# Edge-window classification split between ScalarE and VectorE, plus rescheduled row statistics and state splitting in the last layer

A Trainium2 kernel in raw Bass, reviewed for correctness before it was run.

## The reference

~~~python
import numpy as np
import jax
import jax.numpy as jnp
def _softmax(x, axis=-1):
    return jax.nn.softmax(x, axis=axis)
def _gelu(x):
    return jax.nn.gelu(x, approximate=True)
def _silu(x):
    return jax.nn.silu(x)
def _sigmoid(x):
    return jax.nn.sigmoid(x)
def _layernorm(x, axis=-1, eps=1e-05):
    m = jnp.mean(x, axis=axis, keepdims=True)
    v = jnp.var(x, axis=axis, keepdims=True)
    return (x - m) / jnp.sqrt(v + eps)
def _scatter_add(tgt, idx, src, axis=0):
    return tgt.at[idx].add(src)
def _segment_sum(src, seg, n):
    return jax.ops.segment_sum(src, seg, n)
kernel_name = 'mk_gnn_resnorm_d1_gnn_r32_bd027d'
def setup_inputs(seed: int=0):
    np.random.seed(seed)
    _w = jnp.asarray
    def _rec_inputs():
        import jax
        import jax.numpy as jnp
        _gk = jax.random.key(seed)
        x = -0.000202 + 1 * jax.random.normal(jax.random.fold_in(_gk, 1), (50000, 128), jnp.float32)
        _s = jax.random.randint(jax.random.fold_in(_gk, 2), (12500,), 0, 50000, jnp.int32)
        _d = jax.random.randint(jax.random.fold_in(_gk, 3), (12500,), 0, 50000, jnp.int32)
        _loop = jnp.arange(50000, dtype=jnp.int32)
        src = jnp.concatenate([_s, _d, _loop])
        dst = jnp.concatenate([_d, _s, _loop])
        _o = jnp.argsort(dst, stable=True)
        src = src[_o]
        dst = dst[_o]
        return (x, src, dst)
    x, src, dst = _rec_inputs()
    def _L0_gnn_setup():
        import jax, jax.numpy as jnp
        import numpy as np
        NUM_LAYERS = 4
        HIDDEN = 128
        N_NODES = 50000
        N_EDGES = 25000
        def _gru_cell(inp, h, w_ih, w_hh, b_ih, b_hh):
            gi = inp @ w_ih.T + b_ih
            gh = h @ w_hh.T + b_hh
            i_r, i_z, i_n = jnp.split(gi, 3, axis=-1)
            h_r, h_z, h_n = jnp.split(gh, 3, axis=-1)
            r = jax.nn.sigmoid(i_r + h_r)
            z = jax.nn.sigmoid(i_z + h_z)
            n = jnp.tanh(i_n + r * h_n)
            return (1.0 - z) * n + z * h
        key = jax.random.key(seed)
        ks = jax.random.split(key, 8)
        s = 1.0 / np.sqrt(HIDDEN)
        node_embed = jax.random.normal(ks[0], (N_NODES, HIDDEN), dtype=jnp.float32)
        edge_index = jax.random.randint(ks[1], (2, N_EDGES), 0, N_NODES, dtype=jnp.int64)
        weight = jax.random.normal(ks[2], (NUM_LAYERS, HIDDEN, HIDDEN), dtype=jnp.float32) * s
        w_ih = jax.random.normal(ks[3], (3 * HIDDEN, HIDDEN), dtype=jnp.float32) * s
        w_hh = jax.random.normal(ks[4], (3 * HIDDEN, HIDDEN), dtype=jnp.float32) * s
        b_ih = jax.random.normal(ks[5], (3 * HIDDEN,), dtype=jnp.float32) * s
        b_hh = jax.random.normal(ks[6], (3 * HIDDEN,), dtype=jnp.float32) * s
        return {'node_embed': node_embed, 'edge_index': edge_index, 'weight': weight, 'w_ih': w_ih, 'w_hh': w_hh, 'b_ih': b_ih, 'b_hh': b_hh}
    _L0_gnn_all = _L0_gnn_setup()
    _L0_gnn_in = {k: v for k, v in _L0_gnn_all.items() if k in ('weight', 'w_ih', 'w_hh', 'b_ih', 'b_hh')}
    del _L0_gnn_all
    return {'x': x, 'src': src, 'dst': dst, 'L0_gnn_weight': _L0_gnn_in['weight'], 'L0_gnn_w_ih': _L0_gnn_in['w_ih'], 'L0_gnn_w_hh': _L0_gnn_in['w_hh'], 'L0_gnn_b_ih': _L0_gnn_in['b_ih'], 'L0_gnn_b_hh': _L0_gnn_in['b_hh']}
def reference(x, src, dst, L0_gnn_weight, L0_gnn_w_ih, L0_gnn_w_hh, L0_gnn_b_ih, L0_gnn_b_hh):
    import jax
    import jax.numpy as jnp
    def _L0_gnn_ref(node_embed, edge_index, weight, w_ih, w_hh, b_ih, b_hh):
        import jax, jax.numpy as jnp
        import numpy as np
        NUM_LAYERS = 4
        HIDDEN = 128
        N_NODES = 50000
        N_EDGES = 25000
        def _gru_cell(inp, h, w_ih, w_hh, b_ih, b_hh):
            gi = inp @ w_ih.T + b_ih
            gh = h @ w_hh.T + b_hh
            i_r, i_z, i_n = jnp.split(gi, 3, axis=-1)
            h_r, h_z, h_n = jnp.split(gh, 3, axis=-1)
            r = jax.nn.sigmoid(i_r + h_r)
            z = jax.nn.sigmoid(i_z + h_z)
            n = jnp.tanh(i_n + r * h_n)
            return (1.0 - z) * n + z * h
        src = edge_index[0]
        dst = edge_index[1]
        n_nodes = node_embed.shape[0]
        x = node_embed
        for l in range(NUM_LAYERS):
            m = x @ weight[l]
            agg = jax.ops.segment_sum(m[src], dst, num_segments=n_nodes)
            x = _gru_cell(agg, x, w_ih, w_hh, b_ih, b_hh)
        return x + node_embed
    edge_index = jnp.stack([src, dst])
    x = _layernorm(x + _L0_gnn_ref(x, edge_index, L0_gnn_weight, L0_gnn_w_ih, L0_gnn_w_hh, L0_gnn_b_ih, L0_gnn_b_hh), axis=-1)
    return x
_drawn_inputs = setup_inputs
def setup_inputs(seed=0):
    import zlib
    import numpy as np
    out = dict(_drawn_inputs(seed))
    spreads = {}
    factors = {}
    for name, (base, spread) in spreads.items():
        noise = np.random.default_rng([zlib.crc32(name.encode()), seed]).standard_normal(out[name].shape)
        drawn = base * np.exp(spread * noise) if base else spread * noise
        out[name] = jnp.asarray(drawn.astype(out[name].dtype))
    for name, factor in factors.items():
        out[name] = (out[name] * factor).astype(out[name].dtype)
    return out
~~~

## The kernel before

This version passed the check below.

Parts that the change does not touch are left out, as marked.

~~~python
from contextlib import ExitStack
import concourse.bass as bass
from concourse import mybir
F32 = mybir.dt.float32
F32R = mybir.dt.float32r
I32 = mybir.dt.int32
U8 = mybir.dt.uint8
ALU = mybir.AluOpType
ACT = mybir.ActivationFunctionType
P = 128
BANK = 512
D = 128
ROWS = 125
SIXTEENTHS = 112
RPP = 4
BLK = ROWS * RPP
CP = ROWS
COLS = RPP * CP
SP = ROWS + 1
HPITCH = COLS + 2
PARTS = (slice(0, SIXTEENTHS), slice(SIXTEENTHS, ROWS))
SPANS = ((0, 42), (42, 84), (84, SP))
TILES = len(SPANS)
WIDTHS = tuple(RPP * (min(hi, ROWS) - lo) for lo, hi in SPANS)
FROM = tuple(RPP * lo for lo, hi in SPANS)
SELW = RPP * SP
CAP = TILES * P
HALF = COLS // 2
RING = 5
UNROLL = 10
CHUNK = 120
EC = 600
FINE = 24
MF = EC // FINE
WROWS = 14
WIN = FINE * WROWS
ROUNDS = 15
SLOTS = 8 * ROUNDS
def live(r):
    return max(0, 160 - 28 * r), WIN - 19 * r
EPS = 1e-5
ROWLAG = 2
OUTLAG = 9
PRE = 3
LATE = 2
RAMP = 4
UNSPLIT = 10
AWAKE = 18, 1, 1, 2
WARMING = 9, 24, 6
V_ONEHOT = 4
V_ROWS = V_ONEHOT + 4
V_BIAS = V_ROWS + 5 + 1
V_WEIGHTS = V_BIAS + 1
V_EDGES = V_WEIGHTS + 3
V_COUNTED = V_EDGES + 4
V_SCALED = V_COUNTED + 2
V_KEYS = V_SCALED + 2
V_SRC = V_KEYS + 2 * ROUNDS - 1 + 3
V_SLOTS = V_SRC + 2
V_IDX = V_SLOTS + 1
V_CHECKS = V_IDX + 2
V_TABLES = V_CHECKS + 1
V_FLAG = V_TABLES + 1
def build(nc, x, src, dst, weight, w_ih, w_hh, b_ih, b_hh, out):
    N = x.shape[0]
    E = src.shape[0]
    L = weight.shape[0]
    NB = N // BLK
    GROUPS = NB // UNROLL
    TURNS = NB // RING
    EP = E // EC
    NCH = E // CHUNK
    NF = E // FINE
    assert TILES * FROM[1] == SELW and NB * BLK == N and GROUPS * UNROLL == NB and EP * EC == E and NCH * CHUNK == E and NB <= P and EP <= P
    assert WIN >= FINE + max(WIDTHS) + P + 1
    edge_sum = nc.dram_tensor("edge_sum", [N, D], F32, kind="Internal").ap()
    states = [x] + [nc.dram_tensor(f"state_{l}", [N, D], F32, kind="Internal").ap() for l in range(1, L)]
    columns = [None] + [nc.dram_tensor(f"columns_{l}", [NB, P, COLS], F32, kind="Internal").ap() for l in range(1, L)]
# ... lines 79 to 84 left out
    with ctx:
        def sb(name, shape, dt=F32):
            return ctx.enter_context(nc.sbuf_tensor(name, shape, dt))
        def ps(name, cols):
            return ctx.enter_context(nc.psum_tensor(name, [P, cols], F32))
        def sem(name):
            return ctx.enter_context(nc.semaphore(name))
# ... lines 92 to 95 left out
        range_start = sb("range_start", [P, TILES])
        start_row = sb("start_row", [P, TILES * NB])
        cand = sb("cand", [P, MF + 1])
        whh_hi = sb("whh_hi", [P, 3 * D], F32R)
        whh_lo = sb("whh_lo", [P, 3 * D], F32R)
        wf_hi = sb("wf_hi", [P, L, 3 * D], F32R)
        wf_lo = sb("wf_lo", [P, L, 3 * D], F32R)
        bih = sb("bih", [P, 3])
        bhh = sb("bhh", [P, 3])
        bsum = sb("bsum", [P, 3])
        stat = sb("stat", [P, 16])
        sums = sb("sums", [P, 16])
        chunk_i = sb("chunk_i", [P, TILES], I32)
        edge_dl = sb("edge_dl", [P, TILES, NB])
        edge_src = sb("edge_src", [P, NB + RING + 2, TILES], I32)
        idx = sb("idx", [P, RING, TILES], I32)
        gate = sb("gate", [P, 1])
        checks = sb("checks", [P, 1])
        flag_i = sb("flag_i", [1, 1], I32)
        words = [2 * EC + 1 + TILES * (3 * WIN + 1) + 2 * TILES * NB + 7 * CAP + (2 * L + 9) * D +
                 3 * CHUNK + (3 + RPP) * D]
        sel8_mem = sb("sel8", [P, max(NB * SELW, 4 * words[0])], U8)
        sel8 = sel8_mem[:, 0:NB * SELW].rearrange("p (b c) -> p b c", c=SELW)
        taken = [0]
        def early(cols, dt=F32):
# ... lines 121 to 275 left out
        s_y = sem("residual_added")
        s_bn = sem("row_stats")
        s_mv = sem("row_moments")
        s_eps = sem("variance_plus_eps")
        s_rstd = sem("rstd_made")
        s_nmr = sem("shift_made")
        s_olast = sem("last_rows_ready_by_vector")
        s_ohalf = sem("half_of_last_block_rows_copied_by_vector")
        s_zero = sem("gather_buffers_cleared")
        s_idx = [sem(f"block_indices_copied_{u}") for u in range(RING)]
        s_clear = sem("sums_cleared")
        s_flag = sem("checks_added_up")
        s_count = sem("valid_edges_counted")
        s_sum0 = sem("edge_sum_cleared")
        s_eld = [sem(f"edge_rows_loaded_{l}") for l in range(L)]
        s_ego = [sem(f"edge_rows_gathered_{l}") for l in range(L)]
        s_ediag = sem("destinations_on_diagonal")
        s_ebc = sem("destinations_broadcast")
        s_esum = sem("edge_row_summed")
        s_ev = sem("edge_row_vector_steps")
        s_esc = sem("edge_row_scattered")
        s_agld = sem("edge_sums_loaded")
        block = ctx.enter_context(nc.Block())
        def blocks(eng, step):
            for u in range(UNROLL):
                step(0, u, u == 0, False)
# ... lines 302 to 304 left out
            for u in range(UNROLL):
                step(GROUPS - 1, u, False, u == UNROLL - 1)
        def after(i, u, k=1):
            i, u = i + (u + k) // UNROLL, (u + k) % UNROLL
            return UNROLL * i + u, u, i
# ... lines 310 to 326 left out
        def ends(tile):
            return tile == TILES - 1
        def of_first(tile, parts, whole, l):
            return (whole, l * NB + 1) if ends(tile) else (parts, (TILES - 1) * l + tile + 1)
        def turn(i, u):
            return UNROLL // RING * i + u // RING
        def half_done(i, u, at):
            if u % RING != at % RING:
                return None
# ... lines 336 to 339 left out
            return slice(hu, hu + RING), turn(hi, hu)
        def exists(i, u, k):
            return not isinstance(i, int) or UNROLL * i + u + k < NB
        def exists_before(i, u, k):
            return not isinstance(i, int) or UNROLL * i + u >= k
        def one_by_one(eng, step):
# ... lines 346 to 349 left out
        def _(sp):
# ... lines 351 to 386 left out
            def fast_path():
                for l in range(L):
# ... lines 389 to 398 left out
                    def step(i, u, first, last):
# ... lines 400 to 413 left out
                        elif exists_before(i, u, ROWLAG) and exists(i, u, RING - ROWLAG):
                            sp.wait_ge(s_y, b - ROWLAG + 1)
                            sp.nop(nofuse=True)
                            load_x(b - ROWLAG + RING, u - ROWLAG)
# ... lines 418 to 444 left out
            def general_path():
# ... lines 446 to 476 left out
                sp.wait_ge(s_store[0], 32 * NB * L)
            sp.wait_ge(s_v, V_FLAG)
            flag = sp.value_load(flag_i[0:1, 0:1])
            with sp.If(flag == 0):
# ... lines 481 to 484 left out
        def _(pool):
            nc.gpsimd.memset(dst_i[:, EC:EC + 1], N).then_inc(s_const, 1)
            nc.gpsimd.memset(ones[:, :], 1.0).then_inc(s_const, 1)
            nc.gpsimd.memset(ident[:, :], 0.0).then_inc(s_zero, 1)
            nc.gpsimd.iota(node_of_col[:, :], [[FROM[1], TILES], [1, RPP], [RPP, SP // TILES]], base=0, channel_multiplier=0,
                           allow_small_or_imprecise_dtypes=True).then_inc(s_const, 1)
            nc.gpsimd.iota(start_row[:, :].rearrange("p (j b) -> p j b", j=TILES), [[FROM[1], TILES], [BLK, NB]], base=0,
                           channel_multiplier=0, allow_small_or_imprecise_dtypes=True).then_inc(s_const, 1)
            nc.gpsimd.iota(range_start[:, :], [[FROM[1], TILES]], base=0, channel_multiplier=BLK,
                           allow_small_or_imprecise_dtypes=True).then_inc(s_const, 1)
            nc.gpsimd.iota(cand[:, MF:MF + 1], [[0, 1]], base=0, channel_multiplier=MF,
                           allow_small_or_imprecise_dtypes=True).then_inc(s_const, 1)
            pool.wait_ge(s_zero, 1)
            nc.gpsimd.affine_select(out=ident[:, :], in_=ident[:, :], compare_op=ALU.not_equal, fill=1.0, base=0,
                                    pattern=[[-1, P]], channel_multiplier=1).then_inc(s_const, 1)
            nc.gpsimd.memset(win_dst[:, :, WIN:WIN + 1], N).then_inc(s_zero, 1)
            nc.gpsimd.memset(gath[:, :, :, :], 0.0).then_inc(s_zero, 1)
            nc.gpsimd.memset(mhalf[:, :, :], -0.5).then_inc(s_zero, 1)
            nc.gpsimd.memset(zeros[:, :], 0.0).then_inc(s_zero, 1)
            for parts in (h_hi, h_lo):
                pads = parts[:, :].bitcast(F32).rearrange("p (r c) -> p r c", c=HPITCH)[:, :, COLS:HPITCH]
                nc.gpsimd.memset(pads, 0.0).then_inc(s_zero, 1)
            nc.gpsimd.memset(before[:, :], 1.0).then_inc(s_zero, 1)
            pool.wait_ge(s_zero, 8)
            nc.gpsimd.affine_select(out=before[:, :], in_=before[:, :], compare_op=ALU.is_gt, fill=0.0, base=0,
                                    pattern=[[-1, CHUNK]], channel_multiplier=1).then_inc(s_zero, 1)
            nc.gpsimd.memset(keys[:, :].rearrange("p (j c) -> p j c", c=P)[:, :, SLOTS:P], 0.0).then_inc(s_keys, 1)
            pool.wait_ge(s_v, V_ROWS)
            for arr, win, arrived in ((dst, win_dst, s_win), (src, win_src, s_winsrc)):
                for j in range(TILES):
                    pool.indirect_dma_start(
                        out=win[0:NB, j, 0:WIN], out_offset=None, in_=arr.rearrange("(r j) -> r j", j=FINE),
                        in_offset=bass.IndirectOffsetOnAxis(ap=chunk_i[0:NB, j:j + 1], axis=0),
                        bounds_check=NF - WROWS, oob_is_err=False).then_inc(arrived, 16)
            pool.wait_ge(s_v, V_COUNTED)
            nc.gpsimd.tensor_tensor(sums[0:NB, 9:10], sums[0:NB, 4:5], sums[0:NB, 5:6], ALU.add).then_inc(s_count, 1)
            pool.wait_ge(s_count, 1)
            nc.gpsimd.tensor_tensor(sums[0:NB, 10:11], sums[0:NB, 9:10], sums[0:NB, 6:7], ALU.add).then_inc(s_count, 1)
            pool.wait_ge(s_full, L)
            pool.wait_ge(s_v, V_SCALED)
            for l, whole in enumerate((rg, zg, narg, diff)):
                nc.gpsimd.tensor_tensor(wf_lo[:, l, :], whole[:, 0:3 * D], wf_hi[:, l, :].bitcast(F32),
                                        ALU.subtract).then_inc(s_wlo, 1)
            last_node = pool.to_reg(N - 1)
            def split_h(l, b, u, behind=None, whole=False, ready=1):
                cols = slice(0, COLS if whole or not halved(l) else HALF)
                pool.wait_ge(s_hhi, l * NB + b + ready)
                if behind is not None:
                    pool.wait_ge(s_e, behind)
                nc.gpsimd.tensor_tensor(part_of(h_lo, u)[:, cols], hT[:, u % RING, cols], part_of(h_hi, u)[:, cols].bitcast(F32),
                                        ALU.subtract).then_inc(s_hlo, 1)
            def root(s, k):
                pool.wait_ge(s_eps, k + 1)
                nc.gpsimd.tensor_tensor(rstd[:, s, :], veps[:, s, :], mhalf[:, 0:s.stop - s.start, :],
                                        ALU.pow).then_inc(s_rstd, 1)
            def gather(l, b, u, t, used):
                g = l * NB + b
                if used:
                    pl, pb = (l - 1, NB - RING + b) if isinstance(b, int) and b < RING else (l, b - RING)
                    if unsplit(pl, pb):
                        pool.wait_ge(s_pA, pl * NB + pb + 1)
                    else:
                        pool.wait_ge(s_glo, split_blocks(pl, pb) + 1)
                if isinstance(b, int) and b < RING and l == 0:
                    pool.wait_ge(s_v, V_IDX)
                else:
                    pool.wait_ge(s_idx[u % RING], 16 * (TURNS * l + t))
# ... lines 552 to 558 left out
            for c in range(PRE):
                split_h(0, c, c, None, True)
            for c in range(RING):
                gather(0, c, c, 0, False)
            def fast_path():
                for l in range(L):
                    def step(i, u, first, last):
                        b = UNROLL * i + u
                        if first and l:
                            for v in range(RING):
                                pool.wait_ge(s_store[v], 32 * TURNS * l)
                            for c in range(RING - 1 if l == L - 1 else RING):
                                gather(l, c, c, 0, True)
                        coming = on_from(l, i, u, PRE)
                        if coming:
                            split_h(*coming[:3], l * NB + b if exists_before(i, u, 1) else None)
                        half = half_done(i, u, RING + ROWLAG + 1) if l == L - 1 else None
                        if half:
                            root(*half)
                        if l == L - 1 and opening(i) and u < RING + 2:
                            gather(l, u + RING - 1, u + RING - 1, (u + RING - 1) // RING, True)
                        if exists(i, u, RING) and not (l == L - 1 and opening(i) and u < RING + 1):
                            gather(l, b + RING, u, turn(i, u) + 1, True)
                    blocks(pool, step)
                    if l == L - 1:
                        root(slice(RING, UNROLL - LATE), TURNS - 1)
                        root(slice(UNROLL - LATE, UNROLL), TURNS)
            def general_path():
                for l in range(L):
# ... lines 588 to 607 left out
                    one_by_one(pool, one)
            pool.wait_ge(s_v, V_FLAG)
            flag = pool.value_load(flag_i[0:1, 0:1])
            with pool.If(flag == 0):
# ... lines 612 to 615 left out
        def _(pe):
            pe.wait_ge(s_const, 7)
            pe.wait_ge(s_v, V_ONEHOT)
            for j in range(TILES):
                last = nc.tensor.matmul(pA[0:NB, j * (MF + 1):(j + 1) * (MF + 1)], onehot[0:EP, j * NB:(j + 1) * NB],
# ... lines 621 to 636 left out
            def turn_h(g, u, loaded, loads, start):
# ... lines 638 to 642 left out
                last.then_inc(s_pH, 1)
            pe.wait_ge(s_v, V_WEIGHTS)
            pe.wait_ge(s_full, L)
            for c in range(PRE):
# ... lines 647 to 651 left out
            pe.wait_ge(s_hhi, PRE)
            pe.wait_ge(s_v, V_KEYS + 2 * WARMING[0])
            keep_busy(WARMING[1])
            pe.wait_ge(s_v, V_SRC)
            for j in range(TILES):
                last = nc.tensor.transpose(pA[:, BANK + j * NB:BANK + (j + 1) * NB],
                                           slot_src[0:NB, j * P:(j + 1) * P], ident[0:NB, 0:NB])
            last.then_inc(s_tab, 1)
            pe.wait_ge(s_v, V_SLOTS)
            for j in range(TILES):
                last = nc.tensor.transpose(pA[:, j * NB:(j + 1) * NB], slot_dl[0:NB, j * P:(j + 1) * P], ident[0:NB, 0:NB])
            last.then_inc(s_tab, 1)
            pe.wait_ge(s_v, V_CHECKS)
            pe.wait_ge(s_wfc, L)
            pe.wait_ge(s_wlo, L)
# ... lines 667 to 685 left out
            def product(l, u, bank, c, sides, begins=True, ends=True):
# ... lines 687 to 695 left out
                return last
            def r_on_state(l, b, u, start, halves, ready=1):
                g = l * NB + b
                pe.wait_ge(s_hlo, g + ready)
                if halves:
                    pe.wait_ge(s_hlov, g + 1 - NB)
# ... lines 702 to 723 left out
            def r_on_sums(l, b, u):
# ... lines 725 to 727 left out
                nc.tensor.matmul(bank, wf_lo[:, l, 0:D], a_hi[:, u % RING, :], start=False, stop=False)
                pe.wait_ge(s_alo, l * NB + b + 1)
                nc.tensor.matmul(bank, wf_hi[:, l, 0:D], a_lo[:, u % RING, :], start=False, stop=True).then_inc(s_R, 1)
            def n_on_sums(l, b, u, reused):
# ... lines 732 to 739 left out
            def turn_last(l):
# ... lines 741 to 747 left out
                last.then_inc(s_pO, 1)
            def turn_back(l, b, u, start, added=None):
                g = l * NB + b
                pe.wait_ge(s_new, g + 1)
                if l == L - 1:
                    if start:
                        pe.wait_ge(s_o, l * NB)
                    elif added is not None:
                        pe.wait_ge(s_y, added)
                else:
                    at_least(s_o, g, start and l == 0)
# ... lines 759 to 804 left out
            def general_path():
                for l in range(L):
# ... lines 807 to 834 left out
                    one_by_one(pe, one)
            pe.wait_ge(s_v, V_FLAG)
            flag = pe.value_load(flag_i[0:1, 0:1])
            with pe.If(flag == 0):
                fast_path()
            with pe.Else():
                general_path()
        @block.scalar
        def _(act):
            act.wait_ge(s_const, 7)
            nc.scalar.activation(gate[:, :], ones[:, 0:1], ACT.Sigmoid)
            nc.scalar.copy(ident_r[:, :], ident[:, :]).then_inc(s_identr, 1)
            act.wait_ge(s_wt, 1)
            nc.scalar.copy(wT[:, :, :].rearrange("p l d -> p (l d)"), pH[:, 0:L * D]).then_inc(s_wtc, 1)
            nc.scalar.copy(wihT[:, :], pO[:, 0:3 * D]).then_inc(s_wtc, 1)
            nc.scalar.copy(whh_hi[:, :], pR[:, 0:3 * D]).then_inc(s_wtc, 1)
            for l, bank in enumerate((pZ, pHN, pIN, pH)):
                act.wait_ge(s_wf, l + 1)
                nc.scalar.copy(wf_hi[:, l, :], bank[:, 0:3 * D]).then_inc(s_wfc, 1)
                nc.scalar.copy((rg, zg, narg, diff)[l][:, 0:3 * D], bank[:, 0:3 * D]).then_inc(s_full, 1)
            def copy_turned(g, u):
                act.wait_ge(s_pH, g + 1)
                nc.scalar.copy(hT[:, u % RING, :], pH[:, 0:COLS]).then_inc(s_hT, 1)
                nc.scalar.copy(part_of(h_hi, u), pH[:, 0:COLS]).then_inc(s_hhi, 1)
            copy_turned(0, 0)
            act.wait_ge(s_v, V_KEYS)
            nc.scalar.copy(tmp_c[0:NB, :, 0:live(0)[0]], tmp_a[0:NB, :, 0:live(0)[0]]).then_inc(s_ahead, 1)
            for c in range(1, PRE):
                copy_turned(c, c)
# ... lines 864 to 885 left out
            def r_gate(l, b, u, start):
# ... lines 887 to 889 left out
                act.wait_ge(s_R, g + 1)
                nc.scalar.activation(rg[:, :], pR[:, 0:COLS], ACT.Sigmoid, bias=bsum[:, 0:1]).then_inc(s_r, 1)
            def n_gate(l, b, u):
                act.wait_ge(s_t2, l * NB + b + 1)
                nc.scalar.activation(n_bank(u), narg[:, :], ACT.Tanh, bias=bih[:, 2:3]).then_inc(s_n, 1)
            def z_gate(l, b, u):
                act.wait_ge(s_Z, l * NB + b + 1)
                nc.scalar.activation(pZ[:, 0:COLS], pZ[:, 0:COLS], ACT.Sigmoid, bias=bsum[:, 1:2]).then_inc(s_z, 1)
            def rows_out(l, b, u, stored):
                act.wait_ge(s_pO, l * NB + b + 1)
# ... lines 900 to 994 left out
            def general_path():
                act.wait_ge(s_hlo, PRE)
                for l in range(L):
# ... lines 998 to 1008 left out
                    one_by_one(act, one)
            act.wait_ge(s_v, V_FLAG)
            flag = act.value_load(flag_i[0:1, 0:1])
            with act.If(flag == 0):
# ... lines 1013 to 1016 left out
        def _(dve):
            steps = [0]
            def done(ins):
                steps[0] += 1
                ins.then_inc(s_v, 1)
                dve.wait_ge(s_v, steps[0])
            v = nc.vector
            n_ = slice(0, NB)
# ... lines 1025 to 1050 left out
            done(v.tensor_scalar(wide_c[0:EP, :], wide_a[0:EP, :], 1.0, None, ALU.is_equal, ALU.add,
                                 accum_out=sums[0:EP, 2:3]))
            dve.wait_ge(s_w, 5 * 16)
            done(v.tensor_tensor(bsum[:, :], bih[:, :], bhh[:, :], ALU.add))
            assert steps[0] == V_BIAS
            dve.wait_ge(s_wtc, 3)
            done(v.tensor_tensor(whh_lo[:, :], pR[:, 0:3 * D], whh_hi[:, :].bitcast(F32), ALU.subtract))
            assert steps[0] == V_WEIGHTS
            e_ = slice(0, EP)
            done(v.tensor_tensor(checks[e_, :], sums[e_, 0:1], sums[e_, 1:2], ALU.subtract))
            done(v.scalar_tensor_tensor(checks[e_, :], checks[e_, :], float(EC), sums[e_, 2:3], ALU.add, ALU.subtract))
            done(v.tensor_tensor(checks[0:1, :], checks[0:1, :], cand[0:1, 0:1], ALU.add))
            assert steps[0] == V_EDGES
            dve.wait_ge(s_win, TILES * 16)
            done(v.tensor_tensor(tmp_b[n_, :, :], win_dst[n_, :, 0:WIN], win_dst[n_, :, 1:WIN + 1], ALU.is_equal))
            for j in range(TILES):
                last = v.tensor_scalar(tmp_a[n_, j, :], win_dst[n_, j, 0:WIN], range_start[n_, j:j + 1], None, ALU.subtract)
            done(last)
            done(v.scalar_tensor_tensor(tmp_c[n_, :, :], tmp_a[n_, :, :], 0.0, tmp_b[n_, :, :], ALU.is_ge, ALU.mult))
            for j in range(TILES):
                last = v.scalar_tensor_tensor(tmp_b[n_, j, :], tmp_a[n_, j, :], float(WIDTHS[j]), tmp_c[n_, j, :],
                                              ALU.is_lt, ALU.mult, accum_out=sums[n_, 4 + j:5 + j])
            done(last)
            assert steps[0] == V_COUNTED
            done(v.tensor_scalar(dl_i[n_, :, :], tmp_a[n_, :, :], 0.0, float(max(WIDTHS) - 1), ALU.max, ALU.min))
            done(v.tensor_scalar(key_i[n_, :, :], dl_i[n_, :, :], 16, 1 << 30, ALU.logical_shift_left, ALU.bitwise_or))
            assert steps[0] == V_SCALED
            dve.wait_ge(s_winsrc, TILES * 16)
            done(v.tensor_tensor(dl_i[n_, :, :], key_i[n_, :, :], win_src[n_, :, :], ALU.bitwise_or))
            done(v.tensor_tensor(tmp_a[n_, :, :], dl_i[n_, :, :].bitcast(F32), tmp_b[n_, :, :], ALU.mult))
            assert steps[0] == V_KEYS
            dve.wait_ge(s_keys, 1)
            def best(j, r):
                return keys[n_, j * P + 8 * r:j * P + 8 * r + 8]
            cur, nxt = tmp_a, tmp_c
            for r in range(ROUNDS):
                lo, hi = live(r)
# ... lines 1088 to 1132 left out
            def low_gathered(l, b, u):
                dve.wait_ge(s_ghi, split_blocks(l, b) + 1)
                v.tensor_tensor(g_lo[:, u % 2, :, :], gath[:, u % RING, :, :], g_hi[:, u % 2, :, :].bitcast(F32),
                                ALU.subtract).then_inc(s_glo, 1)
            def low_h(l, b, u):
                dve.wait_ge(s_hhi, l * NB + b + 1)
                v.tensor_tensor(part_of(h_lo, u)[:, HALF:COLS], hT[:, u % RING, HALF:COLS],
                                part_of(h_hi, u)[:, HALF:COLS].bitcast(F32), ALU.subtract).then_inc(s_hlov, 1)
            def low_part(l, b, u, summed=False):
                dve.wait_ge(s_ahi, l * NB + b + 1)
                if summed:
                    dve.wait_ge(s_pA, l * NB + b + 1)
                v.tensor_tensor(by_rows(a_lo[:, u % RING, :]), sums_of if summed else by_rows(aggT[:, :]), by_rows(a_hi[:, u % RING, :].bitcast(F32)),
                                ALU.subtract).then_inc(s_alo, 1)
            def aggregate(l, b, u, start=False):
                g = l * NB + b
                if not start:
                    dve.wait_ge(s_alo, g)
                dve.wait_ge(s_hhi, g + 1)
                dve.wait_ge(s_pA, g + 1)
                v.tensor_tensor(by_rows(aggT[:, :]), sums_of, by_rows(hT[:, u % RING, :]), ALU.add).then_inc(s_agg, 1)
            def first_aggregate(l, j, start):
                if j == 0 and not start:
                    dve.wait_ge(s_alo, l * NB)
                dve.wait_ge(s_hhi, l * NB + 1)
                dve.wait_ge(*of_first(j, s_pA0, s_pA, l))
                v.tensor_tensor(of_rows(aggT[:, :], j), sums_of_rows(first_bank(j), j), of_rows(hT[:, 0, :], j),
                                ALU.add).then_inc(s_agg if ends(j) else s_agg0, 1)
            def first_low_part(l, j):
                dve.wait_ge(*of_first(j, s_ahi0, s_ahi, l))
                v.tensor_tensor(of_rows(a_lo[:, 0, :], j), of_rows(aggT[:, :], j),
                                of_rows(a_hi[:, 0, :].bitcast(F32), j), ALU.subtract).then_inc(s_alo if ends(j) else s_alo0, 1)
            def r_times_hn(l, b, u):
                g = l * NB + b
                dve.wait_ge(s_HN, g + 1)
                dve.wait_ge(s_r, g + 1)
                v.scalar_tensor_tensor(narg[:, :], pHN[:, 0:COLS], bhh[:, 2:3], rg[:, :],
                                       ALU.add, ALU.mult).then_inc(s_t1, 1)
            def n_argument(l, b, u):
                g = l * NB + b
# ... lines 1173 to 1175 left out
            def difference(l, b, u):
                dve.wait_ge(s_n, l * NB + b + 1)
                v.tensor_tensor(diff[:, :], hT[:, u % RING, :], n_bank(u), ALU.subtract).then_inc(s_d, 1)
            def product(l, b, u):
                g = l * NB + b
                dve.wait_ge(s_z, g + 1)
                dve.wait_ge(s_d, g + 1)
                v.tensor_tensor(diff[:, :], pZ[:, 0:COLS], diff[:, :], ALU.mult).then_inc(s_e, 1)
            def new_state(l, b, u, stored=None, turned=None):
                g = l * NB + b
# ... lines 1186 to 1191 left out
            def residual(b, u, xu, loads, written=None):
# ... lines 1193 to 1196 left out
                v.scalar_tensor_tensor(y_rows[:, u, :], x_rows[:, xu, :], 2.0,
                                       bank_of_rows(L - 1, u)[0:ROWS, 0:RPP * D], ALU.mult, ALU.add).then_inc(s_y, 1)
            def row_stats(b, u):
                dve.wait_ge(s_y, b + 1)
                for k in range(RPP):
                    last = v.bn_stats(bn[:, u, k, :], y_rows[:, u, k * D:(k + 1) * D])
                last.then_inc(s_bn, 1)
            def moments(s, k, blocks_done):
                dve.wait_ge(s_bn, blocks_done)
                v.tensor_tensor(mv[:, s, :, 0], bn[:, s, :, 1], bn[:, s, :, 4], ALU.add)
                v.scalar_tensor_tensor(mv[:, s, :, 1], bn[:, s, :, 2], D * EPS, bn[:, s, :, 5], ALU.add, ALU.add)
                v.tensor_tensor(mv[:, s, :, 2], bn[:, s, :, 1], bn[:, s, :, 4], ALU.subtract).then_inc(s_mv, 1)
            def squared_difference(s, k):
                dve.wait_ge(s_mv, 2 * k + 1)
                v.scalar_tensor_tensor(mv[:, s, :, 3], mv[:, s, :, 2], 0.25, mv[:, s, :, 2],
                                       ALU.mult, ALU.mult).then_inc(s_mv, 1)
            def variance(s, k):
                dve.wait_ge(s_mv, 2 * k + 2)
                v.scalar_tensor_tensor(veps[:, s, :], mv[:, s, :, 1], 1.0 / D, mv[:, s, :, 3],
                                       ALU.mult, ALU.add).then_inc(s_eps, 1)
            def shift(s, k):
                dve.wait_ge(s_rstd, k + 1)
                v.scalar_tensor_tensor(nmr[:, s, :], mv[:, s, :, 0], -0.5, rstd[:, s, :],
                                       ALU.mult, ALU.mult).then_inc(s_nmr, 1)
            def fast_path():
                for l in range(L):
# ... lines 1223 to 1232 left out
                    def step(i, u, first, last):
                        b = UNROLL * i + u
                        if first:
                            if l == 0:
                                select(1)
                            first_aggregate(l, 0, l == 0)
                            first_low_part(l, 0)
                            first_aggregate(l, 1, l == 0)
                            first_low_part(l, 1)
                            first_aggregate(l, 2, l == 0)
                            first_low_part(l, 2)
                            if l == 0:
                                for c in range(2, RAMP):
                                    select(c)
                        added = final and exists_before(i, u, ROWLAG)
                        half = half_done(i, u, RING + ROWLAG) if final else None
                        shifted = half_done(i, u, OUTLAG) if final else None
                        ramp = isinstance(i, int) and i == 0 and u < RAMP
                        if last:
                            renew(*after(i, u, -1))
                        if ramp and u:
                            renew(*after(i, u, -1))
                        if ramp and u == 3:
                            aggregate(l, 4, 4)
                        r_times_hn(l, b, u)
                        if shifted:
                            shift(*shifted)
                        if not ramp and not last:
                            renew(*after(i, u, -1))
                        n_argument(l, b, u)
                        if ramp and u == 3:
                            low_part(l, 4, 4)
                        summed = after(i, u, 1 if ramp else 2)[:2] if exists(i, u, 2) else None
                        if summed and not (ramp and u == 3):
                            aggregate(l, *summed)
                        if added and not ramp:
                            remainder(*after(i, u, -ROWLAG))
                            row_stats(*after(i, u, -ROWLAG)[:2])
                        if half:
                            moments(*half, RING * (half[1] + 1))
                        if l == 0 and exists(i, u, RAMP) and not ramp:
                            select(after(i, u, RAMP)[0])
                        difference(l, b, u)
                        if half:
                            squared_difference(*half)
                        if not opening(i) and exists(i, u, 3) and not final:
                            low_gathered(l, *after(i, u, 3)[:2])
                        coming = on_from(l, i, u, PRE)
                        coming = coming if coming and halved(coming[0]) else None
                        if coming and not ramp and not last:
                            low_h(*coming[:3])
                        if summed and not (ramp and u == 3):
                            low_part(l, *summed)
                        if ramp and u == 3:
                            aggregate(l, 5, 5)
                        product(l, b, u)
                        if coming and ramp:
                            low_h(*coming[:3])
                        if half:
                            variance(*half)
                        if ramp and u == 3:
                            low_part(l, 5, 5)
                        if opening(i) and not unsplit(l, b + 3):
                            low_gathered(l, *after(i, u, 3)[:2])
                        if added and ramp:
                            remainder(*after(i, u, -ROWLAG))
                            row_stats(*after(i, u, -ROWLAG)[:2])
                        if l == 0 and ramp:
                            select(RAMP + u)
                        if last:
                            renew(b, u, i)
                            if coming:
                                low_h(*coming[:3])
                            if not final:
                                dve.wait_ge(s_pO, (l + 1) * NB)
                                dve.wait_ge(s_store[u % RING], 32 * (TURNS * (l + 1) - 1))
# ... lines 1309 to 1336 left out
            def general_path():
                dve.wait_ge(s_zero, 9)
                v.memset(pA[:, 0:SELW], 0.0).then_inc(s_clear, 1)
                for l in range(L):
                    def edge_row(r, first):
# ... lines 1342 to 1345 left out
                        v.tensor_scalar(e_diag[:, :], ident[0:CHUNK, 0:CHUNK], e_dstf[:, :], None,
                                        ALU.mult).then_inc(s_ediag, 1)
                        dve.wait_ge(s_ebc, k + 1)
                        v.tensor_scalar(e_same[:, :], pZ[0:CHUNK, 0:CHUNK], e_dstf[:, :], None,
                                        ALU.is_equal).then_inc(s_ev, 1)
                        dve.wait_ge(s_ev, 5 * k + 2)
                        v.scalar_tensor_tensor(e_junk[:, :], e_same[:, :], 1.0, before[:, :], ALU.mult, ALU.mult,
                                               accum_out=e_dup[:, :]).then_inc(s_ev, 1)
                        dve.wait_ge(s_ev, 5 * k + 3)
                        v.scalar_tensor_tensor(e_at[:, :], e_dup[:, :], 65536.0, e_dstf[:, :],
                                               ALU.mult, ALU.add).then_inc(s_ev, 1)
                        dve.wait_ge(s_esum, k + 1)
                        v.tensor_tensor(e_new[:, :], pHN[0:CHUNK, 0:D], e_old[:, :], ALU.add).then_inc(s_ev, 1)
# ... lines 1359 to 1382 left out
_INS = ['x', 'src', 'dst', 'L0_gnn_weight', 'L0_gnn_w_ih', 'L0_gnn_w_hh', 'L0_gnn_b_ih', 'L0_gnn_b_hh']
_OUTS = [((50000, 128), 'float32')]
def kernel(**inputs):
# ... lines 1386 to 1391 left out
    for name in _INS:
        a = _np.ascontiguousarray(inputs[name])
        arrays[f"in_{name}_dram"] = a
        args.append(nc.dram_tensor(f"in_{name}_dram", a.shape, _mybir.dt.from_np(a.dtype), kind="ExternalInput").ap())
    for i, (shape, dtype) in enumerate(_OUTS):
        dt = _mybir.dt.from_np(_np.dtype(dtype))
        args.append(nc.dram_tensor(f"out_{i}_dram", shape, dt, kind="ExternalOutput").ap())
# ... lines 1399 to 1403 left out
~~~

## The change

The setup phase should shorten VectorE's serial chain. ScalarE computes, from each window, the centred distance `|2*dst - 2*start + 1 - width|` and the offset `dst - start`, so VectorE needs one fused compare-and-count per tile instead of three steps. In the last layer the row-statistics chain is spread over two steps, so that dependent VectorE operations have other work between them. GpSimd's split of the coming state block is paced behind the low part of the sums rather than behind the previous gate product.

~~~diff
--- before.py
+++ after.py
@@ -51,9 +51,9 @@
 V_ROWS = V_ONEHOT + 4
 V_BIAS = V_ROWS + 5 + 1
 V_WEIGHTS = V_BIAS + 1
 V_EDGES = V_WEIGHTS + 3
-V_COUNTED = V_EDGES + 4
+V_COUNTED = V_EDGES + 2
 V_SCALED = V_COUNTED + 2
 V_KEYS = V_SCALED + 2
 V_SRC = V_KEYS + 2 * ROUNDS - 1 + 3
 V_SLOTS = V_SRC + 2
@@ -104,8 +104,10 @@
         bhh = sb("bhh", [P, 3])
         bsum = sb("bsum", [P, 3])
         stat = sb("stat", [P, 16])
         sums = sb("sums", [P, 16])
+        minus_start = sb("minus_start", [P, TILES])
+        minus_middle = sb("minus_middle", [P, TILES])
         chunk_i = sb("chunk_i", [P, TILES], I32)
         edge_dl = sb("edge_dl", [P, TILES, NB])
         edge_src = sb("edge_src", [P, NB + RING + 2, TILES], I32)
         idx = sb("idx", [P, RING, TILES], I32)
@@ -285,8 +287,10 @@
         s_idx = [sem(f"block_indices_copied_{u}") for u in range(RING)]
         s_clear = sem("sums_cleared")
         s_flag = sem("checks_added_up")
         s_count = sem("valid_edges_counted")
+        s_minus = sem("negative_range_starts_made")
+        s_dist = sem("distances_in_windows_made")
         s_sum0 = sem("edge_sum_cleared")
         s_eld = [sem(f"edge_rows_loaded_{l}") for l in range(L)]
         s_ego = [sem(f"edge_rows_gathered_{l}") for l in range(L)]
         s_ediag = sem("destinations_on_diagonal")
@@ -496,8 +500,14 @@
                            allow_small_or_imprecise_dtypes=True).then_inc(s_const, 1)
             pool.wait_ge(s_zero, 1)
             nc.gpsimd.affine_select(out=ident[:, :], in_=ident[:, :], compare_op=ALU.not_equal, fill=1.0, base=0,
                                     pattern=[[-1, P]], channel_multiplier=1).then_inc(s_const, 1)
+            nc.gpsimd.iota(minus_start[:, :], [[-FROM[1], TILES]], base=0, channel_multiplier=-BLK,
+                           allow_small_or_imprecise_dtypes=True).then_inc(s_minus, 1)
+            nc.gpsimd.iota(minus_middle[:, 0:TILES - 1], [[-2 * FROM[1], TILES - 1]], base=1 - WIDTHS[0], channel_multiplier=-2 * BLK,
+                           allow_small_or_imprecise_dtypes=True).then_inc(s_minus, 1)
+            nc.gpsimd.iota(minus_middle[:, TILES - 1:TILES], [[0, 1]], base=-2 * FROM[TILES - 1] + 1 - WIDTHS[TILES - 1],
+                           channel_multiplier=-2 * BLK, allow_small_or_imprecise_dtypes=True).then_inc(s_minus, 1)
             nc.gpsimd.memset(win_dst[:, :, WIN:WIN + 1], N).then_inc(s_zero, 1)
             nc.gpsimd.memset(gath[:, :, :, :], 0.0).then_inc(s_zero, 1)
             nc.gpsimd.memset(mhalf[:, :, :], -0.5).then_inc(s_zero, 1)
             nc.gpsimd.memset(zeros[:, :], 0.0).then_inc(s_zero, 1)
@@ -525,13 +535,15 @@
             for l, whole in enumerate((rg, zg, narg, diff)):
                 nc.gpsimd.tensor_tensor(wf_lo[:, l, :], whole[:, 0:3 * D], wf_hi[:, l, :].bitcast(F32),
                                         ALU.subtract).then_inc(s_wlo, 1)
             last_node = pool.to_reg(N - 1)
-            def split_h(l, b, u, behind=None, whole=False, ready=1):
+            def split_h(l, b, u, behind=None, whole=False, ready=1, sums=None):
                 cols = slice(0, COLS if whole or not halved(l) else HALF)
                 pool.wait_ge(s_hhi, l * NB + b + ready)
                 if behind is not None:
                     pool.wait_ge(s_e, behind)
+                if sums is not None:
+                    pool.wait_ge(s_alo, sums)
                 nc.gpsimd.tensor_tensor(part_of(h_lo, u)[:, cols], hT[:, u % RING, cols], part_of(h_hi, u)[:, cols].bitcast(F32),
                                         ALU.subtract).then_inc(s_hlo, 1)
             def root(s, k):
                 pool.wait_ge(s_eps, k + 1)
@@ -570,9 +582,11 @@
                             for c in range(RING - 1 if l == L - 1 else RING):
                                 gather(l, c, c, 0, True)
                         coming = on_from(l, i, u, PRE)
                         if coming:
-                            split_h(*coming[:3], l * NB + b if exists_before(i, u, 1) else None)
+                            settled = l == L - 1 and exists(i, u, 3) and not (isinstance(i, int) and i == 0 and u < RAMP)
+                            split_h(*coming[:3], l * NB + b if exists_before(i, u, 1) and not settled else None,
+                                    sums=l * NB + b + 3 if settled else None)
                         half = half_done(i, u, RING + ROWLAG + 1) if l == L - 1 else None
                         if half:
                             root(*half)
                         if l == L - 1 and opening(i) and u < RING + 2:
@@ -847,8 +861,17 @@
             act.wait_ge(s_wt, 1)
             nc.scalar.copy(wT[:, :, :].rearrange("p l d -> p (l d)"), pH[:, 0:L * D]).then_inc(s_wtc, 1)
             nc.scalar.copy(wihT[:, :], pO[:, 0:3 * D]).then_inc(s_wtc, 1)
             nc.scalar.copy(whh_hi[:, :], pR[:, 0:3 * D]).then_inc(s_wtc, 1)
+            act.wait_ge(s_v, V_BIAS)
+            act.wait_ge(s_minus, 3)
+            act.wait_ge(s_win, TILES * 16)
+            for j in range(TILES):
+                last = nc.scalar.activation(tmp_c[0:NB, j, :], win_dst[0:NB, j, 0:WIN], ACT.Abs, bias=minus_middle[0:NB, j:j + 1], scale=2.0)
+            last.then_inc(s_dist, 1)
+            for j in range(TILES):
+                last = nc.scalar.activation(tmp_a[0:NB, j, :], win_dst[0:NB, j, 0:WIN], ACT.Identity, bias=minus_start[0:NB, j:j + 1])
+            last.then_inc(s_dist, 1)
             for l, bank in enumerate((pZ, pHN, pIN, pH)):
                 act.wait_ge(s_wf, l + 1)
                 nc.scalar.copy(wf_hi[:, l, :], bank[:, 0:3 * D]).then_inc(s_wfc, 1)
                 nc.scalar.copy((rg, zg, narg, diff)[l][:, 0:3 * D], bank[:, 0:3 * D]).then_inc(s_full, 1)
@@ -1062,16 +1085,14 @@
             done(v.tensor_tensor(checks[0:1, :], checks[0:1, :], cand[0:1, 0:1], ALU.add))
             assert steps[0] == V_EDGES
             dve.wait_ge(s_win, TILES * 16)
             done(v.tensor_tensor(tmp_b[n_, :, :], win_dst[n_, :, 0:WIN], win_dst[n_, :, 1:WIN + 1], ALU.is_equal))
+            dve.wait_ge(s_dist, 1)
             for j in range(TILES):
-                last = v.tensor_scalar(tmp_a[n_, j, :], win_dst[n_, j, 0:WIN], range_start[n_, j:j + 1], None, ALU.subtract)
+                last = v.scalar_tensor_tensor(tmp_b[n_, j, :], tmp_c[n_, j, :], float(WIDTHS[j] - 1), tmp_b[n_, j, :],
+                                              ALU.is_le, ALU.mult, accum_out=sums[n_, 4 + j:5 + j])
             done(last)
-            done(v.scalar_tensor_tensor(tmp_c[n_, :, :], tmp_a[n_, :, :], 0.0, tmp_b[n_, :, :], ALU.is_ge, ALU.mult))
-            for j in range(TILES):
-                last = v.scalar_tensor_tensor(tmp_b[n_, j, :], tmp_a[n_, j, :], float(WIDTHS[j]), tmp_c[n_, j, :],
-                                              ALU.is_lt, ALU.mult, accum_out=sums[n_, 4 + j:5 + j])
-            done(last)
+            dve.wait_ge(s_dist, 2)
             assert steps[0] == V_COUNTED
             done(v.tensor_scalar(dl_i[n_, :, :], tmp_a[n_, :, :], 0.0, float(max(WIDTHS) - 1), ALU.max, ALU.min))
             done(v.tensor_scalar(key_i[n_, :, :], dl_i[n_, :, :], 16, 1 << 30, ALU.logical_shift_left, ALU.bitwise_or))
             assert steps[0] == V_SCALED
@@ -1245,8 +1266,9 @@
                                 for c in range(2, RAMP):
                                     select(c)
                         added = final and exists_before(i, u, ROWLAG)
                         half = half_done(i, u, RING + ROWLAG) if final else None
+                        spread_out = half_done(i, u, RING + ROWLAG + 1) if final else None
                         shifted = half_done(i, u, OUTLAG) if final else None
                         ramp = isinstance(i, int) and i == 0 and u < RAMP
                         if last:
                             renew(*after(i, u, -1))
@@ -1254,8 +1276,10 @@
                             renew(*after(i, u, -1))
                         if ramp and u == 3:
                             aggregate(l, 4, 4)
                         r_times_hn(l, b, u)
+                        if spread_out:
+                            variance(*spread_out)
                         if shifted:
                             shift(*shifted)
                         if not ramp and not last:
                             renew(*after(i, u, -1))
@@ -1266,16 +1290,13 @@
                         if summed and not (ramp and u == 3):
                             aggregate(l, *summed)
                         if added and not ramp:
                             remainder(*after(i, u, -ROWLAG))
-                            row_stats(*after(i, u, -ROWLAG)[:2])
-                        if half:
-                            moments(*half, RING * (half[1] + 1))
                         if l == 0 and exists(i, u, RAMP) and not ramp:
                             select(after(i, u, RAMP)[0])
                         difference(l, b, u)
-                        if half:
-                            squared_difference(*half)
+                        if added and not ramp:
+                            row_stats(*after(i, u, -ROWLAG)[:2])
                         if not opening(i) and exists(i, u, 3) and not final:
                             low_gathered(l, *after(i, u, 3)[:2])
                         coming = on_from(l, i, u, PRE)
                         coming = coming if coming and halved(coming[0]) else None
@@ -1284,13 +1305,15 @@
                         if summed and not (ramp and u == 3):
                             low_part(l, *summed)
                         if ramp and u == 3:
                             aggregate(l, 5, 5)
+                        if half:
+                            moments(*half, RING * (half[1] + 1))
                         product(l, b, u)
+                        if half:
+                            squared_difference(*half)
                         if coming and ramp:
                             low_h(*coming[:3])
-                        if half:
-                            variance(*half)
                         if ramp and u == 3:
                             low_part(l, 5, 5)
                         if opening(i) and not unsplit(l, b + 3):
                             low_gathered(l, *after(i, u, 3)[:2])
~~~

## The check

The check is the build for the chip, then a run in the instruction-level simulator with its race detector on. The run must end, and the outputs must be finite and agree with the reference within bounds. The ways it can end:

A. it passes
B. a data race: two accesses to the same memory (SBUF, PSUM or DRAM) that nothing orders, a PSUM bank conflict among them
C. a semaphore race: a wait that different increments can meet, or an increment or clear that is not ordered with a wait and can change what the wait sees
D. deadlock or hang: instructions wait on each other for ever, whether the build finds the cycle, the simulator stops, or the run times out
E. NaN or inf turns up in an output or on the way
F. wrong values: finite, but they differ from the reference by more than the check allows
G. a read of memory that was never written or still holds another tile's data, or an access out of bounds
H. the build refuses the kernel: no space, an operand or instruction that the hardware rules do not allow, or a check of the builder such as low-precision accumulation
I. the chip stops the program with an error

## The review, before the run

**Range test.** `WIDTHS` is (168, 168, 164), `FROM` is (0, 168, 336) and `BLK` is 500. With t = dst − start, the new test is |2t + 1 − W| ≤ W − 1, which holds exactly for 0 ≤ t ≤ W − 1.
- The two-column iota gives −336j − 167 − 1000p, which is correct for tiles 0 and 1.
- The last column gives −672 + 1 − 164 − 1000p, which is correct for width 164.
- All values stay near 10^5, so fp32 is exact. `tmp_a` equals the old subtraction.

**Counts on `s_v`.** After `V_EDGES` there are two `done` calls: the equality, and the last tile of the count loop. This matches `V_COUNTED = V_EDGES + 2`, and later constants are relative to it. GpSimd reads `sums` columns 4 to 6 only after `V_COUNTED`.

**New semaphores.** `s_minus` gets three increments, all from GpSimd, and ScalarE waits for 3. `s_dist` gets two, both from ScalarE in order, and VectorE waits for 1 before reading `tmp_c` and 2 before reading `tmp_a`. `s_const` stays at 7, and `s_zero` is untouched.

**`tmp_a` and `tmp_c`.**
- ScalarE writes them after `V_BIAS`, `s_minus` and all 48 of `s_win`. The last wide check precedes `V_BIAS`.
- The VectorE steps between `V_BIAS` and the old write points touch `whh_lo`, `checks` and `tmp_b` only.
- Later writers are VectorE after its own reads, or ScalarE's copy behind `V_KEYS`.
- ScalarE's reads of `win_dst` end before `s_dist` reaches 2, so reuse as `sel8` is ordered.
- The in-place `tmp_b` update is elementwise, per tile, and follows a completed `done`.

**Setup deadlock.** ScalarE now blocks on `s_win` before the `wf` copies. `s_win` needs GpSimd past `V_ROWS`, which needs PE's first matmuls. The `s_wtc` copies VectorE waits for are issued before the new block. No shown dependency loops back.

**`split_h` pacing.**
- `s_alo >= l*NB + b + 3` means `low_part(b+2)` is done.
- Outside the ramp this runs in VectorE step b, after `product(b-1)` in step b−1. The new wait therefore implies the dropped `s_e >= l*NB + b`, and any protection of `h_lo` remains.
- At the boundary, ramp steps 0 to 3 finish low parts 0 to 5. Step 4 finishes block 6, giving count 7 = b + 3.
- The tail is guarded by `exists(i, u, 3)`. The largest wait is 300 + 96 + 3 = 399 of 400.
- The gather for block b+2 was issued in an earlier GpSimd step, also in the last layer's opening, where step u issues u + 4.

**Statistics chain.**
- For k = 0, step 7 runs `moments` and `squared_difference`, step 8 runs `variance`, GpSimd's `root` is in its step 8, and `shift` is in step 9.
- GpSimd step 8 now needs VectorE step 8's low part, which still precedes the `shift` that waits on `s_rstd`. There is no cycle.
- `moments` needs `s_bn >= 5(k+1)`. Those five blocks have their statistics by step 6, and step 7 adds block 5, which is not read.
- `s_mv` still takes 2k+1 then 2k+2 in order. `bn` slots are rewritten from step 5k+12, after `moments` at 5k+7.
- In the last group k = 18 runs at u = 7, 8, 9, so no variance is lost. At i = 0, u = 3, `half_done` should return nothing because there is no earlier half.
- A later `variance` only delays `root`, so reuse of `rstd` and `veps` is no looser.

**Build.** Two tensors add 24 bytes per partition before padding, and there are two more semaphores. The `Abs` and `Identity` inputs appear to be int32. The Trainium skill's page "ScalarE: Activation LUTs" says cheap functions such as these appear in every set, and its PSUM page lists ScalarE reads of any dtype. Negative iota steps are small.

**Least trusted place.** ScalarE's early writes into `tmp_a` and `tmp_c` deserve the least trust, because their allocation is not shown. The `V_BIAS` wait covers every earlier VectorE user visible here.

Chances: A 87%, B 4%, C 1%, D 3%, E 0.5%, F 1.5%, G 1%, H 2%, I 0%.

Forecast: A.

## The result

The version passed the check. It also gave the right result on a Trainium2 chip.

## Which parts matter

Each of these was run through the same check:

- the change without its part at lines 529 to 574 (from `def split_h(l, b, u, behind=None, whole=False, ready=1):`) of the kernel before: passed the check
- the change without its part at lines 851 to 1073 (from `for l, bank in enumerate((pZ, pHN, pIN, pH)):`) of the kernel before: was refused by the build ("AssertionError:  /   line 1415, in kernel: build(nc, *args) /   line 1030, in build: @block.vector")

## Why

**Range test.** ScalarE computes `ACT.Abs` of `2*dst + minus_middle`, and VectorE compares the result with `float(WIDTHS[j] - 1)` under `ALU.is_le`. With t = dst − start and width W, this is |2t + 1 − W| ≤ W − 1, which holds for 0 ≤ t ≤ W − 1. The widths are 168, 168 and 164, so the middles are not evenly spaced (−167, −503, −835 in partition 0). The third column therefore has its own iota, with base −2·336 + 1 − 164 = −835. A single three-column iota would have given −839, which accepts t from 2 to 165 instead of 0 to 163. Two valid places would be dropped and two belonging to the next range would be taken.

The comparison has no slack at the edge: t = 0 gives exactly 167 against the bound 167 in the wide tiles. The affine values are integers of at most about 10^5 in size, exact in fp32.

**Step counts.** VectorE now makes two `done` calls between `V_EDGES` and `V_COUNTED`, and the constant is `V_EDGES + 2`. In the run without the part at lines 851 to 1073, VectorE still made four calls against that constant, and the build raised an `AssertionError` from the vector block. The printed text does not name the assertion; `assert steps[0] == V_COUNTED` is the one that the counts predict. That part and the constant must therefore change together.

**Hand-over of `tmp_c` and `tmp_a`.** ScalarE writes both after `act.wait_ge(s_v, V_BIAS)`, three `s_minus` increments and all 48 of `s_win`. VectorE reads `tmp_c` after `dve.wait_ge(s_dist, 1)` and `tmp_a` after `dve.wait_ge(s_dist, 2)`. ScalarE is the only engine that increments `s_dist`, and it does so in order.

The new block cannot hang on `s_wtc`. ScalarE issues its three `s_wtc` copies first, and VectorE passes `V_BIAS` before it waits for them. Had ScalarE waited for `V_COUNTED` instead, it would have stood before its `s_dist` increments while VectorE stood at `s_dist` before reaching `V_COUNTED`: a deadlock (not run).

**GpSimd pacing.** In the settled steps of the last layer, `split_h` waits for `s_alo >= l*NB + b + 3`, which is `low_part(b+2)`. VectorE issues that in its step b, after `product(b-1)` in step b−1, so the dropped wait on `s_e` is implied.

The ramp steps do not use the new wait. They finish low parts 0 to 5, and step 4 finishes block 6, which gives 7 = b + 3. The guard `exists(i, u, 3)` keeps the largest wait at 399 of 400.

The run that kept the old pacing also passed. In that run the rest of the change passed without this part.

**Statistics chain.** For the first half, step 7 runs `moments` and `squared_difference`, step 8 runs `variance`, and step 9 runs `shift`. Each still waits on `s_bn`, `s_mv` or `s_rstd`.

GpSimd's step 8 first waits for VectorE's `low_part(10)`, then runs `root`. In VectorE's code order, `variance` and `low_part(10)` both stand before the `shift` that needs `root`, so no cycle closes there. Had `shift` also moved into step 8 ahead of `low_part(10)`, VectorE would have waited there for `root` while GpSimd waited for `low_part(10)` (not run).

**Not settled.** No run removes the statistics part alone. The allocation of `tmp_a` and `tmp_c`, the number of `h_lo` slots and the PE steps of the fast path are left out of the print. For those, the passing run is the evidence. Nothing shows a timing, or which of `fast_path` and `general_path` the flag chose in these runs.

## On a chip

The version also gave the right result on a Trainium2 chip. That does not by itself show that `Abs` and `Identity` return exact integers from the real tables: a non-zero flag sends the kernel to `general_path`, and the print does not show which path ran. The Trainium skill's page "ScalarE: Activation LUTs" lists identity among the functions with a budget of 1 ULP, a stop criterion for generating the tables and not a promise of exactness. Nothing shown tells whether the new schedule is faster.

## The review in hindsight

The forecast of A was right. Three steps decided it: the range test worked out per tile with the separate base for width 164; the two `done` calls counted against `V_EDGES + 2`; and the placing of `low_part(b+2)` after `product(b-1)`, checked at the ramp boundary and at the tail.

Two closings were weaker than they could have been. The review says `half_done` "should return nothing" at i = 0, u = 3. The kernel before already calls `half_done(i, u, RING + ROWLAG + 1)` on GpSimd for `root`, so the same call had already passed and VectorE now agrees with it by construction.

"All values stay near 10^5, so fp32 is exact" covers the multiply-add but not the table function after it. The compare has no margin at its edge, since 167 is tested against 167, so exactness of `Abs` deserved its own line. The chip run gave the right result, but it does not isolate this point.

## What to carry to other kernels

When a step moves to another engine, recount every hand-numbered progress constant. Here the run with the old steps and the new constant was refused at build.

When one wait replaces another, find both producers in their engine's code order and show that the new one comes later, at the ramp and at the tail as well as in the steady steps. Code order alone does not serve for DMAs, which may complete out of the order of issue. When a range test is folded into a centred absolute value, work the end points with numbers for each distinct width, and note whether the comparison leaves any margin for rounding.
